# A change to a kernel

A Trainium2 kernel in raw Bass. Each change is traced through the code before it is run; then its result is given, and at the end why.

## The inputs

The reference program's inputs, by name, type and shape:

~~~text
x: float32 [16, 256, 256]
ctx_1024: float32 [16, 256, 256]
L0_attn_in_proj_w: float32 [256, 544]
L0_attn_conv_w: float32 [4, 1, 544]
L0_attn_conv_b: float32 [544]
L0_attn_theta: float32 [1, 1, 32, 8, 4]
L0_attn_decay_slopes: float32 [28]
L0_attn_anchor_slopes: float32 [4]
L0_attn_score_scale: float32 [32]
L0_attn_deriv_logits: float32 [3]
L0_attn_norm_scale: float32 [64]
L0_attn_W_re: float32 [32, 8]
L0_attn_W_im: float32 [32, 8]
L0_attn_out_proj_w: float32 [256, 256]
L0_xattn_Wq: float32 [256, 256]
L0_xattn_bq: float32 [256]
L0_xattn_Wk: float32 [256, 256]
L0_xattn_bk: float32 [256]
L0_xattn_Wv: float32 [256, 256]
L0_xattn_bv: float32 [256]
L0_xattn_Wo: float32 [256, 256]
L0_xattn_bo: float32 [256]
L0_ffn_W_Q: float32 [256, 256]
L0_ffn_W_K: float32 [256, 256]
L0_ffn_W_O: float32 [256, 256]
L0_ffn_W_inv: float32 [256, 256]
L0_ffn_V_fwd: float32 [8, 256, 64]
L0_ffn_W_fwd: float32 [8, 256, 64]
L0_ffn_U_fwd: float32 [8, 256, 64]
L0_ffn_b_fwd: float32 [8, 256]
L0_ffn_V_inv: float32 [8, 256, 64]
L0_ffn_W_inv_exp: float32 [8, 256, 64]
L0_ffn_U_inv: float32 [8, 256, 64]
L0_ffn_b_inv: float32 [8, 256]
L0_ffn_router_w1: float32 [256, 256]
L0_ffn_router_b1: float32 [256]
L0_ffn_router_w2: float32 [8, 256]
L0_ffn_router_b2: float32 [8]
L0_ffn_alpha_bi: float32 []
L0_ffn_expert_bias: float32 [8]
~~~

## The kernel

This version passes the check below. Parts that the changes do not touch are left out, as marked.

~~~python
import concourse.bass as bass
from concourse import mybir
from contextlib import ExitStack
import math
import numpy as np
F32 = mybir.dt.float32
F32R = mybir.dt.float32r
I32 = mybir.dt.int32
ALU = mybir.AluOpType
ACT = mybir.ActivationFunctionType
AX = mybir.AxisListType
P = 128
B, L, D = 16, 256, 256
AT_CORR, AT_TOPK, AT_WEIGHTS, AT_APPLY, AT_BACK = 2, 3, 5, 5, 7
SEQ = 2
T = SEQ * L
NCHUNK = B // SEQ
NQ = T // P
DT = D // P
HEADS, HD, M, ANCHORS, TAPS = 32, 8, 4, 4, 4
NZ = 4
NS = SEQ * HEADS
XH, XD = 16, 16
TOPK = int(math.log(L + 1))
KEXP, R = 8, 64
NJ = 2 * KEXP * R // P
# ... lines 27 to 33 stand in the diff
        for n in names:
            kind, *which = n if isinstance(n, tuple) else (n,)
# ... lines 36 to 39 left out
    def tick(self, kind, *which):
        order = self.order[kind]
        assert order[self.next[kind] % len(order)] == which, (self.prefix, kind, which)
        self.next[kind] += 1
        return self.sem[kind], 1
    def at(self, i, kind, *which):
        order = self.order[kind]
        return self.sem[kind], i * len(order) + order.index(which) + 1
def each(kinds, over):
    return [(kind, n) for n in over for kind in kinds.split()]
# ... lines 50 to 60 stand in the diff
SPEC = ["qa", "qb", "ka", "kb", "va", "vb"]
PE_B = Steps("pe_b", each("xf cf ot out", range(2)) + SPEC + ["corr", "wt", "wf"])
# ... lines 63 to 67 left out
PE_C = Steps("pe_c", each("xT out", range(2)) + each("h", range(4)) + ["logit", "wT"] + each("w c x", range(NJ)))
ACT_C = Steps("act_c", each("xT", range(2)) + each("h", range(4)) + ["exp", "whigh", "wT"] + each("c", range(NJ)))
# ... lines 70 to 77 stand in the diff
BANK_C = {("xT", 0): 5, ("xT", 1): 6, ("h", 0): 7, ("h", 1): 5, ("h", 2): 6, ("h", 3): 7, ("logit",): 7,
          ("wT",): 7}
# ... lines 80 to 94 left out
def chunks(t, stages):
    return [t - n if 0 <= t - n < NCHUNK else None for n in range(stages)]
def is_first(i):
    return isinstance(i, int) and i == 0
def decoder_kernel(nc, x, ctx_in, in_proj, conv_w, conv_b, theta, decay, anchor, score, deriv, norm_sc,
# ... lines 100 to 103 left out
    with ctx:
        def sb(name, shape, dt=F32):
            return ctx.enter_context(nc.sbuf_tensor(name, shape, dt))
        def sem(name):
            return ctx.enter_context(nc.semaphore(name))
        ctx.enter_context(nc.allow_non_contiguous_dma("small weights, once"))
# ... lines 110 to 122 stand in the diff
        mask = sb("mask", [P, 2 * T], mybir.dt.bfloat16)
        wsr = sb("wsr", [P, DT, HEADS])
        cw = sb("cw", [P, NZ, TAPS])
        cb = sb("cb", [P, NZ])
        thn = sb("thn", [P, 2, M])
        sw = sb("sw", [NS, 6])
# ... lines 129 to 135 stand in the diff
        fdft = sb("fdft", [P, 2, L])
        fidft = sb("fidft", [P, 2, L])
# ... lines 138 to 156 left out
        zs = sb("zs", [NS, L])
        den = sb("den", [NS, L])
        pair = sb("pair", [P, L], F32R)
        sc = sb("sc", [P, 4, 2, T])
        sq = sb("sq", [P, 2, 2, T])
        acc = sb("acc", [P, 2, 2, T])
# ... lines 163 to 167 left out
        x2 = sb("x2", [P, NQ, D])
# ... lines 169 to 199 left out
        nkt = cum[:, 1, :].rearrange("p (t n) -> p t n", t=DT)
        rw2 = x2[0:KEXP, 0, :]
# ... lines 202 to 208 stand in the diff
        y8s = x1[0:HD, 3, 0:2 * M * HD].rearrange("p (c m n) -> p c m n", c=2, m=M)
        n8 = x1[0:HD, 3, 64:64 + 2 * M].rearrange("p (c m) -> p c m", c=2)
        ybase = x1[:, 2, 64:64 + 2 * M * HD]
# ... lines 212 to 215 left out
        ps = ctx.enter_context(nc.psum_tensor("ps", [P, 8, T], F32))
# ... lines 217 to 221 left out
        ready = sem("ready")
        made, folded = sem("made"), sem("folded")
# ... lines 224 to 227 left out
            return tok(ap, i).rearrange("b (h p) d -> p (b h) d", p=P)
        def bb(ap, shape):
# ... lines 230 to 240 stand in the diff
            k = b * HEADS
            LOADS_S += [(c32[k:k + HEADS, 0:4], conv_w[:, 0, 2 * D:].rearrange("a p -> p a")),
# ... lines 243 to 246 left out
        LOADS_S += [(y8[:, 0, :, :], w_re.rearrange("(h m) n -> h m n", m=M)),
                    (y8[:, 1, :, :], w_im.rearrange("(h m) n -> h m n", m=M)),
                    (n8[:, :, :], norm_sc.rearrange("(c h m) -> h c m", c=2, m=M)),
# ... lines 250 to 257 stand in the diff
            LOADS_X += [(bqk[:, n, :], src.rearrange("(a n) -> a n", a=1))]
        for dst, src in ((fq, f_q), (fk, f_k), (fo, f_o), (fi, f_inv), (fr, r_w1)):
            LOADS_RAW += [(dst, src.rearrange("(t p) n -> p t n", p=P))]
        for dst, src in list(zip(raw_v, (v_fwd, w_fwd, w_inv, v_inv))) + list(zip(raw_u, (u_fwd, u_inv))):
# ... lines 262 to 318 left out
        FOLD = ([("bo", 0)] + [(m, t) for m in ("ot", "it", "rt") for t in range(DT)] + [("w2", 0), ("bt", 0)]
                + [(m, t) for m in ("nq", "nk") for t in range(DT)]
                + [(m, br, t) for m in ("mv", "mw", "mr") for br in range(2) for t in range(DT)]
                + [("up", j) for j in range(NJ)] + [("bp", 0)])
# ... lines 323 to 325 left out
        def fold_part(u):
            if u is None:
                return range(FOLD_EARLY)
            return range(FOLD_EARLY + u * FOLD_STEP, min(FOLD_EARLY + (u + 1) * FOLD_STEP, len(FOLD)))
# ... lines 330 to 332 left out
        def _(pe):
# ... lines 334 to 430 left out
            def a_transpose(i, t):
# ... lines 432 to 436 left out
                last.then_inc(*PE_A.tick("xT", t))
            @staged
            def a_scores(i):
                o = free_a(i, "zs")
                pe.wait_ge(*ACT_A.at(i, "xT", 1))
                for b in range(SEQ):
                    for t in range(DT):
# ... lines 444 to 452 stand in the diff
                o = free_a(i, "pe", h)
                pe.wait_ge(*VEC_A.at(i, "plow"))
                pe.wait_ge(*ACT_A.at(i, "phigh"))
                spread_heads(o, h).then_inc(*PE_A.tick("pe", h))
            @staged
            def a_project(i, j):
                o = free_a(i, "z", j)
                pe.wait_ge(*ACT_A.at(i, "xT", 1))
                for t in range(DT):
# ... lines 462 to 477 stand in the diff
                for h in range(2):
                    pe.wait_ge(*VEC_A.at(i, "both", h))
# ... lines 480 to 483 left out
                last.then_inc(*PE_A.tick("S"))
            @staged
            def a_factor(i, h):
# ... lines 487 to 493 stand in the diff
                o = free_a(i, "out", n)
# ... lines 495 to 498 left out
                last.then_inc(*PE_A.tick("out", n))
            @staged
            def b_transform(i, name, t):
                src = cin if name == "cf" else x1
# ... lines 503 to 513 left out
            def b_spectrum(i, name):
# ... lines 515 to 529 left out
            def b_corr(i):
                o = free_b(i, "corr")
                pe.wait_ge(*VEC_B.at(i, "cb2"))
                for part in range(2):
                    last = mm(o[0:BH, 0:L], cspec[:, part, :], fidft[:, part, :], start=(part == 0), stop=(part == 1))
                last.then_inc(*PE_B.tick("corr"))
            @staged
            def b_wt(i):
# ... lines 538 to 574 left out
            def c_transpose(i, t):
                pe.wait_ge(*VEC_B.at(i, "norm", NQ - 1))
                o = free_c(i, "xT", t)
                for q in range(NQ):
                    last = nc.tensor.transpose(o[:, q * P:(q + 1) * P], x2[:, q, t * P:(t + 1) * P], ident)
                last.then_inc(*PE_C.tick("xT", t))
# ... lines 581 to 589 left out
            def c_logits(i):
# ... lines 591 to 600 left out
            def c_weights(i):
# ... lines 602 to 608 left out
            def c_running(i, j):
# ... lines 610 to 616 left out
            def c_own(i, j):
                br, c = j // 4, (j % 4) * P
                o = free_c(i, "x", j)
                for t in range(DT):
                    last = mm(o, mv[:, t, br, c:c + P], x2t[:, t, :], start=(t == 0), stop=(t == 1))
                last.then_inc(*PE_C.tick("x", j))
            @staged
            def c_spread(i, j):
                o = free_c(i, "w", j)
                pe.wait_ge(*VEC_C.at(i, "wlow"))
                mm(o, sel[:, j, :], wpair[:, :], start=True, stop=True).then_inc(*PE_C.tick("w", j))
            @staged
            def c_out(i, n):
                o = free_c(i, "out", n)
                pe.wait_ge(*VEC_C.at(i, "prod", NJ - 1))
                for q in range(2 * n, 2 * n + 2):
                    d = o[:, (q % 2) * D:(q % 2 + 1) * D]
                    for j in range(NJ):
                        mm(d, prod[:, j, q * P:(q + 1) * P], up[:, j, :], start=(j == 0), stop=False)
# ... lines 636 to 744 stand in the diff
        def _(act):
# ... lines 746 to 759 left out
            def fold(k):
# ... lines 761 to 763 left out
                if kind in ("w2", "bt"):
                    w = KEXP if kind == "w2" else 16
                    dst, src = (w2t[:, :, :] if kind == "w2" else bt), o[:, 0:DT * w].rearrange("p (t n) -> p t n", t=DT)
                elif kind in ("mv", "mw", "mr"):
                    w = D if kind == "mr" else KEXP * R
                    dst, src = {"mv": mv, "mw": mw, "mr": mr}[kind][:, t, name[1], :], o[:, 0:w]
                elif kind == "up":
                    dst, src = up[:, t, :], o[:, 0:D]
                elif kind == "bp":
                    dst, src = bp[:, :], o[0:16, 0:D]
                elif kind == "bo":
                    dst, src = bvo, o[0:1, 0:D]
                else:
                    dst, src = {"ot": fot, "it": fit, "rt": frt, "nq": nqt, "nk": nkt}[kind][:, t, :], o[:, 0:D]
# ... lines 778 to 792 left out
            def a_project(i, j):
# ... lines 794 to 810 left out
            def a_exp(i):
                tables(EXP_LN)
                act.wait_ge(*VEC_A.at(i, "expo"))
                A(zs[:, :], zs[:, :], ACT.Exp).then_inc(*ACT_A.tick("exp"))
                act.wait_ge(*ACT_A.at(i, "exp"))
                if not is_first(i):
                    act.wait_ge(*PE_A.at(i - 1, "fe", 1))
                A(pair[0:NS, :], zs[:, :], ACT.Copy).then_inc(*ACT_A.tick("phigh"))
            @staged
# ... lines 820 to 826 stand in the diff
            def a_gate(i, h):
                tables(SILU_SIN)
                act.wait_ge(*VEC_A.at(i, "tap", 2 + h, 0))
                A(zc[:, 2 + h, :], zc[:, 2 + h, :], ACT.Silu).then_inc(*ACT_A.tick("silu", h))
            @staged
            def a_guard(i):
                act.wait_ge(*VEC_A.at(i, "guard"))
                A(den[:, :], den[:, :], ACT.Square, scale=math.sqrt(EPS)).then_inc(*ACT_A.tick("e"))
            @staged
            def a_angles(i, u):
                tables(SILU_SIN)
                act.wait_ge(*VEC_A.at(i, "frac", u))
                A(hq[:, u % 2, :], frac[:, u % 2, :], ACT.Abs).then_inc(*ACT_A.tick("abs", u))
                if u >= 4:
                    pe_i, pe_u = i, u - 4
# ... lines 842 to 848 stand in the diff
                act.wait_ge(*ACT_A.at(i, "abs", u))
                A(sc[:, u % 4, 1, :], hq[:, u % 2, :], ACT.Sin, bias=quarter[:, 0:1], scale=-2.0 * math.pi)\
                    .then_inc(*ACT_A.tick("cos", u))
# ... lines 852 to 869 stand in the diff
            def a_norm(i):
                tables(EXP_LN)
                act.wait_ge(*VEC_A.at(i, "w"))
                A(den[:, :], den[:, :], ACT.Ln).then_inc(*ACT_A.tick("ln"))
                act.wait_ge(*ACT_A.at(i, "ln"))
                A(den[:, :], den[:, :], ACT.Exp, scale=-0.5).then_inc(*ACT_A.tick("f"))
                act.wait_ge(*ACT_A.at(i, "f"))
                act.wait_ge(*PE_A.at(i, "pe", 1))
                A(pair[0:NS, :], den[:, :], ACT.Copy).then_inc(*ACT_A.tick("fhigh"))
            @staged
            def b_transform(i, name, t):
# ... lines 881 to 887 left out
            def b_spectrum(i, name):
                k = SPEC.index(name)
                act.wait_ge(*PE_B.at(i, name))
                if k == 0 and not is_first(i):
                    act.wait_ge(*PE_B.at(i - 1, "ot", 1))
                A(qkv[:, k, :], ps[:, BANK_B[(name,)], :], ACT.Copy).then_inc(*ACT_B.tick(name))
            @staged
            def b_exp(i):
                tables(EXP_LN)
                act.wait_ge(*VEC_B.at(i, "negmax"))
                A(cor[:, 4, :], cor[:, 0, :], ACT.Exp, bias=sm[:, 8:9]).then_inc(*ACT_B.tick("exp"))
            @staged
            def b_wt(i):
                act.wait_ge(*PE_B.at(i, "wt"))
                A(wtt[:, :, :], ps[:, BANK_B[("wt",)], 0:2 * BH].rearrange("p (a b) -> p a b", a=2), ACT.Copy)\
                    .then_inc(*ACT_B.tick("wt"))
            @staged
            def b_back(i, t):
                act.wait_ge(*PE_B.at(i, "ot", t))
                if t == 0:
                    act.wait_ge(*VEC_B.at(i, "o"))
                A(spec[:, t, :], ps[:, BANK_B[("ot", t)], :], ACT.Copy).then_inc(*ACT_B.tick("ot", t))
            @staged
            def c_transpose(i, t):
                act.wait_ge(*PE_C.at(i, "xT", t))
                A(x2t[:, t, :], ps[:, BANK_C[("xT", t)], :], ACT.Copy).then_inc(*ACT_C.tick("xT", t))
            @staged
            def c_hidden(i, n):
# ... lines 916 to 922 left out
            def c_exp(i):
                tables(EXP_LN)
                act.wait_ge(*VEC_C.at(i, "sub"))
                A(lg[:, :, :], lg[:, :, :], ACT.Exp).then_inc(*ACT_C.tick("exp"))
            @staged
            def c_weights(i):
                act.wait_ge(*PE_C.at(i, "wT"))
                A(wT[:, :], ps[0:2 * KEXP, BANK_C[("wT",)], :], ACT.Copy).then_inc(*ACT_C.tick("wT"))
                A(wpair[0:2 * KEXP, :], ps[0:2 * KEXP, BANK_C[("wT",)], :], ACT.Copy).then_inc(*ACT_C.tick("whigh"))
            @staged
            def c_tile(i, j):
                act.wait_ge(*PE_C.at(i, "c", j))
                if j >= 2:
                    act.wait_ge(*VEC_C.at(i, "prod", j - 2))
# ... lines 937 to 1032 stand in the diff
            pool.wait_ge(ready, 2)
            @staged
            def rstd(i, k, VEC, OWN):
                pool.wait_ge(*VEC.at(i, "aggr", NQ - 1))
# ... lines 1037 to 1041 left out
            def turn(a, b, c, d):
                rstd(c, 1, VEC_B, POOL_B)
                rstd(d, 2, VEC_C, POOL_C)
                rstd(b, 0, VEC_A, POOL_A)
# ... lines 1046 to 1048 left out
        def _(dve):
# ... lines 1050 to 1097 left out
            link(V.tensor_copy(ybase, ps[:, 2, 0:2 * M * HD]))
            for c in range(2):
# ... lines 1100 to 1107 stand in the diff
                dve.wait_ge(w_raw, 16 * len(LOADS_RAW))
                link(V.tensor_copy(sel[:, :, :], selraw))
# ... lines 1110 to 1141 left out
            def a_conv(i, j):
                for tap in (2, 1, 0):
                    a_tap(i, j, tap)
# ... lines 1145 to 1160 left out
            def a_split(i):
# ... lines 1162 to 1167 left out
            def a_den(i):
                dve.wait_ge(*ACT_A.at(i, "exp"))
                if i > 0:
                    dve.wait_ge(*ACT_A.at(i - 1, "fhigh"))
                    dve.wait_ge(*VEC_A.at(i - 1, "flow"))
                V.tensor_tensor_scan(den[:, :], mask[0:NS, 1:2].broadcast_to([NS, L]), zs[:, :], 0.0, ALU.mult, ALU.add)\
                    .then_inc(*VEC_A.tick("den"))
                dve.wait_ge(*VEC_A.at(i, "den"))
# ... lines 1176 to 1182 stand in the diff
                    dve.wait_ge(*ACT_A.at(i, "cos", u - 2))
                elif i > 0:
                    dve.wait_ge(*ACT_A.at(i - 1, "cos", UNITS - 2 + u))
# ... lines 1186 to 1191 left out
            def a_poly(i, h):
                dve.wait_ge(*ACT_A.at(i, "p1", h))
                TT(g[:, h, :], g[:, h, :], zc[:, h, :], ALU.mult).then_inc(*VEC_A.tick("p2", h))
                dve.wait_ge(*VEC_A.at(i, "p2", h))
                dve.wait_ge(*PE_A.at(i, "pe", h))
                STT(g[:, h, :], g[:, h, :], dw[:, 0:1], ps[:, BANK_A[("pe", h)], :], ALU.add, ALU.mult)\
# ... lines 1198 to 1206 stand in the diff
            @staged
            def a_scan(i, u):
                flat = sc[:, u % 4, :, :].rearrange("p c t -> p (c t)")
                dve.wait_ge(*VEC_A.at(i, "mom", u))
                V.tensor_tensor_scan(flat, mask[:, 0:2 * T], flat, 0.0, ALU.mult, ALU.add)\
# ... lines 1212 to 1222 stand in the diff
            @staged
            def a_weight(i):
                dve.wait_ge(*PE_A.at(i, "S"))
                dve.wait_ge(*ACT_A.at(i, "e"))
                TT(den[:, :], ps[0:NS, BANK_A[("S",)], 0:L], den[:, :], ALU.add).then_inc(*VEC_A.tick("w"))
            @staged
            def a_factor(i):
                dve.wait_ge(*ACT_A.at(i, "fhigh"))
                dve.wait_ge(*PE_A.at(i, "pe", 1))
                TT(pair[NS:2 * NS, :], den[:, :], pair[0:NS, :].bitcast(F32), ALU.subtract)\
                    .then_inc(*VEC_A.tick("flow"))
            @staged
            def a_heads(i, h):
                dve.wait_ge(*PE_A.at(i, "fe", h))
                dve.wait_ge(*ACT_A.at(i, "silu", h))
# ... lines 1238 to 1244 stand in the diff
                dve.wait_ge(*VEC.at(i, "res", n))
                for q in range(2 * n, 2 * n + 2):
                    V.bn_stats(st[k][:, q, :], xs[:, q, :]).then_inc(*VEC.tick("stats", q))
            def ln_aggr(i, k, VEC):
                dve.wait_ge(*VEC.at(i, "stats", NQ - 1))
# ... lines 1250 to 1258 left out
            def a_residual(i, n):
                dve.wait_ge(*PE_A.at(i, "out", n))
# ... lines 1261 to 1265 left out
                ln_stats(i, 0, xs_a, VEC_A, n)
                if n == 1:
# ... lines 1268 to 1273 stand in the diff
                if not is_first(i):
                    dve.wait_ge(*VEC_B.at(i - 1, "norm", NQ - 1))
                ln_apply(i, 0, xs_a, x1, VEC_A, POOL_A)
            @staged
            def b_products(i):
                dve.wait_ge(*ACT_B.at(i, "kb"))
                dve.wait_ge(*PE_B.at(i, "vb"))
# ... lines 1281 to 1284 left out
            def b_heads(i):
# ... lines 1286 to 1297 left out
            def b_topk(i):
# ... lines 1299 to 1383 left out
            def c_normalise(i):
# ... lines 1385 to 1393 left out
            def c_split(i):
# ... lines 1395 to 1400 left out
            def c_scale(i, j):
                dve.wait_ge(*ACT_C.at(i, "c", j))
                dve.wait_ge(*PE_C.at(i, "w", j))
                TT(cs[:, j % 2, :], cs[:, j % 2, :], ps[:, BANK_C[("w", j)], :], ALU.mult).then_inc(*VEC_C.tick("cw", j))
            @staged
            def c_prod(i, j):
# ... lines 1407 to 1413 left out
            def c_residual(i, n):
# ... lines 1415 to 1418 left out
                ins.then_inc(*VEC_C.tick("res", n))
                ln_stats(i, 2, x2, VEC_C, n)
                if n == 1:
                    ln_aggr(i, 2, VEC_C)
            @staged
# ... lines 1424 to 1512 stand in the diff
    c = np.zeros((P, C_END), np.float32)
    p = np.arange(P)
    c[:, C_ID:C_ID + P] = np.eye(P)
    for h in range(2):
        c[:, C_HS + h * HEADS:C_HS + (h + 1) * HEADS] = 16 * h + p[:, None] // HD == np.arange(HEADS)[None, :]
# ... lines 1518 to 1524 stand in the diff
    c[:, C_M0] = p > 0
# ... lines 1526 to 1529 left out
    fwd = np.concatenate([np.cos(ang), np.sin(ang)], 1)
# ... lines 1531 to 1541 stand in the diff
    return {"consts": c, "dft": fwd.astype(np.float32), "idft": inv.astype(np.float32), "expand": e, "select": s}
# ... lines 1543 to 1565 left out
~~~

## The check

Each version is built for the chip and then run in the instruction-level simulator with its race detector on. The run must end, and the outputs must be finite and agree with the reference within bounds. A version can fail by a data race, a semaphore race, a deadlock, NaN or inf, wrong values, a read of memory that it has not written, or a refusal by the build. The simulator fills memory that was never written with NaN and refuses most reads of bytes that still belong to an earlier tile. The race detector takes semaphore waits and drains, with what follows from them, as order. Queue order serves between TensorE's matmuls and transposes, except in the row-tile case below; on another engine it does not order a compute instruction's write after an earlier compute instruction's read, whatever the distance. It also counts as data races, when nothing orders them, two engines on one PSUM bank and 32-partition quadrant, reads included; two matmuls from different row tiles of one tiling mode into one bank and quadrant; and two Pool instructions in which different Q7 cores both read or both write the same 16 partitions, the cores being counted from each operand's start partition. A wait on an engine's compute instruction covers its earlier compute instructions. Most reads of SBUF or PSUM bytes last written under another tensor's name are refused, padding included.

## Change 1, to the kernel above

~~~diff
--- before.py
+++ after.py
@@ -27,7 +27,7 @@
 UNITS = 2 * M
 EPS = 1e-5
 EXP_LN, SILU_SIN = "natural_log_exp_and_others", "silu_and_others"
-C_ID, C_HS, C_HM, C_POS, C_RN, C_M0, C_E8, C_SG, C_END = 0, 128, 192, 208, 464, 466, 468, 596, 598
+C_ID, C_HS, C_HM, C_POS, C_RN, C_M0, C_E8, C_SG, C_END = 0, 128, 192, 200, 456, 458, 460, 588, 590
 class Steps:
     def __init__(self, prefix, names):
         self.prefix, self.order = prefix, {}
@@ -50,11 +50,11 @@
 LAYER_NORM = each("res", range(2)) + each("stats aggr norm", range(NQ))
 Z_ORDER = [0, 1, 2, 3]
 PE_A = Steps("pe_a", each("xT", range(2)) + ["zs"] + each("z", Z_ORDER) + each("pe", range(2))
-             + each("y", range(UNITS)) + ["S"] + each("fe out", range(2)))
+             + each("y", range(M)) + ["S"] + each("fe out", range(2)))
 VEC_A = Steps("vec_a", [("tap", j, t) for j in Z_ORDER for t in (2, 1, 0)] + [("stap", t) for t in (2, 1, 0)]
               + ["clip", "expo", "plow", "den", "guard", "w", "flow"]
               + each("p2 g both gf y", range(2)) + each("turns frac mom scan", range(UNITS))
-              + [("acc", u) for u in range(UNITS) if u % M] + LAYER_NORM)
+              + [("acc", u) for u in range(2, UNITS)] + LAYER_NORM)
 ACT_A = Steps("act_a", each("xT silu p1", range(2)) + ["zs", "exp", "phigh", "e", "ln", "f", "fhigh"]
               + each("z", Z_ORDER) + each("abs cos sin sq", range(UNITS)))
 POOL_A = Steps("pool_a", ["var", "rstd"])
@@ -70,8 +70,10 @@
 POOL_C = Steps("pool_c", ["var", "rstd"])
 VEC_C = Steps("vec_c", ["cum", "logit", "max", "sub", "sum", "inv", "weight", "wlow"]
               + each("cw prod", range(NJ)) + LAYER_NORM)
-BANK_A = {("xT", 0): 2, ("xT", 1): 1, ("zs",): 2, ("z", 0): 1, ("out", 0): 0, ("out", 1): 0, ("pe", 0): 2, ("z", 1): 1, ("pe", 1): 2, ("z", 2): 0,
-          ("z", 3): 1, ("Y", 0): 2, ("Y", 1): 0, ("S",): 1, ("fe", 0): 1, ("fe", 1): 1}
+BANK_A = {("xT", 0): 2, ("xT", 1): 1, ("zs",): 2, ("z", 0): 1, ("out", 0): 0, ("out", 1): 0, ("z", 1): 0, ("pe", 0): 2, ("pe", 1): 2,
+          ("z", 2): 1, ("z", 3): 1, ("Y", 0): 2, ("Y", 1): 0, ("S",): 1, ("fe", 0): 1, ("fe", 1): 1}
+H = P // 2
+GATE = [(0, 2), (3, 1)]
 BANK_B = {("cf", 0): 3, ("cf", 1): 4, ("xf", 0): 3, ("xf", 1): 4, ("qa",): 3, ("qb",): 4, ("ka",): 3,
           ("kb",): 4, ("va",): 3, ("vb",): 4, ("corr",): 3, ("wt",): 4, ("wf",): 3, ("ot", 0): 4,
           ("ot", 1): 3, ("out", 0): 4, ("out", 1): 3}
@@ -110,13 +112,13 @@
         cst = sb("cst", [P, C_END])
         ident = cst[:, C_ID:C_ID + P]
         hsel = cst[:, C_HS:C_HS + 2 * HEADS].rearrange("p (h k) -> p h k", h=2)
-        headm = cst[:, C_HM:C_HM + 16]
+        headm = cst[:, C_HM:C_HM + H // HD]
         pos = cst[:, C_POS:C_POS + L]
         rn = cst[:, C_RN:C_RN + 2]
         m0, m1 = cst[:, C_M0:C_M0 + 1], cst[:, C_M0 + 1:C_M0 + 2]
         e8 = cst[0:HD, C_E8:C_E8 + P]
         sgn, off = cst[0:NS, C_SG:C_SG + 1], cst[0:NS, C_SG + 1:C_SG + 2]
-        psel = sb("psel", [P, 4, P], F32R)
+        psel = sb("psel", [P, 8, P], F32R)
         sel = sb("sel", [32 + 2 * KEXP, NJ, P], F32R)
         win = sb("win", [P, DT, NZ * P])
         wopj = sb("wopj", [P, DT, D])
@@ -129,7 +131,7 @@
         lt = sb("lt", [NS, L])
         quarter = sb("quarter", [P, 1])
         dw = sb("dw", [P, 4])
-        wy = sb("wy", [P, 2, M, P])
+        wy = sb("wy", [P, 2, M, H])
         wqs, wks, wvs, wos = (sb(n, [P, DT, D]) for n in ("wqs", "wks", "wvs", "wos"))
         bsel = sb("bsel", [32 + 2 * KEXP, 2, P], F32R)
         brow = sb("brow", [32 + 2 * KEXP, 3, D], F32R)
@@ -202,7 +204,7 @@
         selraw = cs[0:32 + 2 * KEXP, :, :].rearrange("p a (b n) -> p (a b) n", n=P)
         b16 = x2[0:2 * KEXP, 1, :]
         bt = x2[:, 2, 0:DT * 2 * KEXP].rearrange("p (t n) -> p t n", t=DT)
-        pselraw = acc[:, 0, 0, :].rearrange("p (k n) -> p k n", n=P)
+        pselraw = acc[:, 0, :, :].rearrange("p c (k n) -> p (c k) n", n=P)
         c32 = x1[0:NS, 0, 0:8]
         c32t = x1[0:NS, 1, 0:16]
         y8 = x1[0:HD, 2, 0:2 * M * HD].rearrange("p (c m n) -> p c m n", c=2, m=M)
@@ -230,11 +232,19 @@
             return ap.broadcast_to(shape)
         LOADS_S, LOADS_A, LOADS_X, LOADS_RAW = [], [], [], []
         LOADS_S += [(cst[:, :], consts), (pselraw, expand)]
-        LOADS_A += [(win[:, :, 0:2 * D], in_proj[:, 0:2 * D].rearrange("(t p) n -> p t n", p=P)),
+        LOADS_A += [(win[:, :, 0:D], in_proj[:, 0:D].rearrange("(t p) n -> p t n", p=P)),
                     (wsr[:, :, :], in_proj[:, 2 * D:2 * D + HEADS].rearrange("(t p) n -> p t n", p=P))]
-        for j in range(4):
+        for j in range(2):
             LOADS_A += [(cw[:, j, :], conv_w[:, 0, j * P:(j + 1) * P].rearrange("a p -> p a"))]
-        LOADS_A += [(cb[:, 0:4], conv_b[0:2 * D].rearrange("(t p) -> p t", p=P)),
+        for j in range(2):
+            for k, q in enumerate(GATE[j]):
+                c, rows_ = D + q * H, slice(k * H, (k + 1) * H)
+                LOADS_A += [(win[:, :, D + j * P + k * H:D + j * P + (k + 1) * H],
+                             in_proj[:, c:c + H].rearrange("(t p) n -> p t n", p=P)),
+                            (cw[rows_, 2 + j, :], conv_w[:, 0, c:c + H].rearrange("a p -> p a")),
+                            (cb[rows_, 2 + j:3 + j], conv_b[c:c + H].rearrange("(p a) -> p a", a=1))]
+                LOADS_X += [(wopj[rows_, j, :], out_proj[q * H:(q + 1) * H, :])]
+        LOADS_A += [(cb[:, 0:2], conv_b[0:D].rearrange("(t p) -> p t", p=P)),
                     (thn[:, :, :], theta[0, 0].rearrange("(t k) h m -> (k h) t m", t=2)),
                     ]
         for b in range(SEQ):
@@ -250,8 +260,7 @@
                     (dl[:, 0:3], deriv.rearrange("(a n) -> a n", a=1).broadcast_to([P, 3]))]
         for dst, src in ((wqs, wq), (wks, wk), (wvs, wv), (wos, wo)):
             LOADS_X += [(dst[:, :, :], src.rearrange("(t p) n -> p t n", p=P))]
-        LOADS_X += [(wopj[:, :, :], out_proj.rearrange("(t p) n -> p t n", p=P)),
-                    (fdft[:, :, :], dft.rearrange("(t p) n -> p t n", p=P)),
+        LOADS_X += [(fdft[:, :, :], dft.rearrange("(t p) n -> p t n", p=P)),
                     (fidft[:, :, :], idft.rearrange("t p n -> p t n")),
                     (borow, bo.rearrange("(a n) -> a n", a=1)), (bvcol, bv.rearrange("(t p) -> p t", p=P))]
         for n, src in enumerate((bq, bk)):
@@ -444,9 +453,9 @@
                         last = mm(o[b * HEADS:(b + 1) * HEADS, 0:L], wsr[:, t, :], xt[:, t, b * L:(b + 1) * L],
                                   start=(t == 0), stop=(t == DT - 1))
                 last.then_inc(*PE_A.tick("zs"))
-            def spread_heads(o, h):
+            def spread_heads(o, k):
                 for b in range(SEQ):
-                    last = mm(o[:, b * L:(b + 1) * L], psel[:, 2 * h + b, :], pair[:, :], start=True, stop=True)
+                    last = mm(o[:, b * L:(b + 1) * L], psel[:, 2 * k + b, :], pair[:, :], start=True, stop=True)
                 return last
             @staged
             def a_spread(i, h):
@@ -462,16 +471,19 @@
                     last = mm(o, win[:, t, j * P:(j + 1) * P], xt[:, t, :], start=(t == 0), stop=(t == DT - 1))
                 last.then_inc(*PE_A.tick("z", j))
             @staged
-            def a_sums(i, u):
-                h, m = divmod(u, M)
+            def a_sums(i, m):
                 if m == 0:
-                    free_a(i, "Y", h)
-                y = ps[:, BANK_A[("Y", h)], :]
-                pe.wait_ge(*VEC_A.at(i, "scan", u))
+                    free_a(i, "Y", 0)
+                    free_a(i, "Y", 1)
+                pe.wait_ge(*VEC_A.at(i, "scan", 2 * m))
+                pe.wait_ge(*VEC_A.at(i, "scan", 2 * m + 1))
                 for c in range(2):
-                    last = mm(y, wy[:, 1 - c, m, :], sc[:, u % 4, c, :], start=(m == 0 and c == 0),
-                              stop=(m == M - 1 and c == 1))
-                last.then_inc(*PE_A.tick("y", u))
+                    for h in range(2):
+                        for r in range(2):
+                            src, dst = slice(r * H, (r + 1) * H), slice((r ^ h) * H, ((r ^ h) + 1) * H)
+                            last = mm(ps[dst, BANK_A[("Y", r)], :], wy[src, 1 - c, m, :], sc[src, (2 * m + h) % 4, c, :],
+                                      start=(m == 0 and c == 0), stop=(m == M - 1 and c == 1))
+                last.then_inc(*PE_A.tick("y", m))
             @staged
             def a_squares(i):
                 o = free_a(i, "S")
@@ -487,7 +499,7 @@
                 o = free_a(i, "fe", h)
                 pe.wait_ge(*VEC_A.at(i, "flow"))
                 pe.wait_ge(*ACT_A.at(i, "fhigh"))
-                spread_heads(o, h).then_inc(*PE_A.tick("fe", h))
+                spread_heads(o, 2 + h).then_inc(*PE_A.tick("fe", h))
             @staged
             def a_out(i, n):
                 pe.wait_ge(*VEC_A.at(i, "y", 1))
@@ -636,109 +648,93 @@
                     last = mm(d, wT[:, q * P:(q + 1) * P], bp[:, :], start=False, stop=True)
                 last.then_inc(*PE_C.tick("out", n))
             def turn(a, b, c, d):
-                b_transform(c, "xf", 0)
-                c_hidden(d, 0)
-                c_hidden(d, 1)
-                c_hidden(d, 2)
-                c_hidden(d, 3)
-                b_transform(c, "xf", 1)
-                c_logits(d)
-                c_running(d, 0)
-                c_own(d, 0)
-                b_spectrum(c, "qa")
-                a_sums(b, 2)
-                if is_first(b):
-                    for k in fold_part(2):
-                        fold(k)
-                c_weights(d)
-                a_sums(b, 3)
-                if is_first(b):
-                    for k in fold_part(3):
-                        fold(k)
-                a_sums(b, 4)
-                if is_first(b):
-                    for k in fold_part(4):
-                        fold(k)
-                b_spectrum(c, "qb")
-                b_spectrum(c, "ka")
-                c_spread(d, 0)
-                b_spectrum(c, "kb")
-                b_spectrum(c, "va")
-                a_sums(b, 5)
-                if is_first(b):
-                    for k in fold_part(5):
-                        fold(k)
-                b_spectrum(c, "vb")
-                c_running(d, 1)
-                c_spread(d, 1)
-                a_sums(b, 6)
-                if is_first(b):
-                    for k in fold_part(6):
-                        fold(k)
-                c_own(d, 1)
-                a_sums(b, 7)
-                if is_first(b):
-                    for k in fold_part(7):
-                        fold(k)
-                a_squares(b)
-                c_running(d, 2)
-                c_spread(d, 2)
-                c_own(d, 2)
-                c_running(d, 3)
-                a_factor(b, 0)
-                c_spread(d, 3)
-                c_own(d, 3)
-                a_factor(b, 1)
-                b_corr(c)
-                c_running(d, 4)
+                b_out(c, 0)
+                b_out(c, 1)
+                c_out(d, 0)
+                c_out(d, 1)
+                a_out(b, 0)
+                a_out(b, 1)
                 a_transpose(a, 0)
-                c_spread(d, 4)
                 a_transpose(a, 1)
-                c_own(d, 4)
                 a_scores(a)
                 a_project(a, 0)
-                c_running(d, 5)
-                a_out(b, 0)
-                c_spread(d, 5)
-                b_wt(c)
-                c_own(d, 5)
-                b_wf(c)
-                c_running(d, 6)
-                c_spread(d, 6)
-                c_own(d, 6)
+                a_project(a, 1)
                 a_spread(a, 0)
-                c_running(d, 7)
-                a_project(a, 1)
-                b_back(c, 0)
-                c_spread(d, 7)
-                b_back(c, 1)
-                a_out(b, 1)
-                c_own(d, 7)
-                b_out(c, 0)
-                b_out(c, 1)
                 a_spread(a, 1)
                 a_project(a, 2)
                 a_project(a, 3)
                 if is_first(a):
                     for k in fold_part(None):
                         fold(k)
-                c_out(d, 0)
-                c_out(d, 1)
+                a_sums(a, 0)
+                if is_first(a):
+                    for k in [*fold_part(0), *fold_part(1)]:
+                        fold(k)
+                a_sums(a, 1)
+                if is_first(a):
+                    for k in [*fold_part(2), *fold_part(3)]:
+                        fold(k)
+                a_sums(a, 2)
+                if is_first(a):
+                    for k in [*fold_part(4), *fold_part(5)]:
+                        fold(k)
+                a_sums(a, 3)
+                if is_first(a):
+                    for k in [*fold_part(6), *fold_part(7)]:
+                        fold(k)
+                a_squares(a)
+                a_factor(a, 0)
+                a_factor(a, 1)
                 if is_first(b):
                     pe.wait_ge(folded, len(FOLD))
                     pe.wait_ge(ready, 2)
                 b_transform(b, "cf", 0)
-                a_sums(a, 0)
-                if is_first(a):
-                    for k in fold_part(0):
-                        fold(k)
                 b_transform(b, "cf", 1)
-                a_sums(a, 1)
-                if is_first(a):
-                    for k in fold_part(1):
-                        fold(k)
+                b_transform(b, "xf", 0)
+                b_transform(b, "xf", 1)
+                b_spectrum(b, "qa")
+                b_spectrum(b, "qb")
+                b_spectrum(b, "ka")
+                b_spectrum(b, "kb")
+                b_spectrum(b, "va")
+                b_spectrum(b, "vb")
+                b_corr(b)
+                b_wt(b)
+                b_wf(b)
+                b_back(b, 0)
+                b_back(b, 1)
                 c_transpose(c, 0)
                 c_transpose(c, 1)
+                c_hidden(c, 0)
+                c_hidden(c, 1)
+                c_hidden(c, 2)
+                c_hidden(c, 3)
+                c_logits(c)
+                c_running(c, 0)
+                c_own(c, 0)
+                c_weights(c)
+                c_spread(c, 0)
+                c_running(c, 1)
+                c_spread(c, 1)
+                c_own(c, 1)
+                c_running(c, 2)
+                c_spread(c, 2)
+                c_own(c, 2)
+                c_running(c, 3)
+                c_spread(c, 3)
+                c_own(c, 3)
+                c_running(c, 4)
+                c_spread(c, 4)
+                c_own(c, 4)
+                c_running(c, 5)
+                c_spread(c, 5)
+                c_own(c, 5)
+                c_running(c, 6)
+                c_spread(c, 6)
+                c_own(c, 6)
+                c_running(c, 7)
+                c_spread(c, 7)
+                c_own(c, 7)
             for t in range(NCHUNK + 3):
                 turn(*chunks(t, 4))
         @block.scalar
@@ -820,7 +816,7 @@
             def a_linear(i, h):
                 act.wait_ge(*VEC_A.at(i, "tap", h, 0))
                 if not is_first(i):
-                    act.wait_ge(*VEC_A.at(i - 1, "mom", M * h + M - 1))
+                    act.wait_ge(*VEC_A.at(i - 1, "mom", UNITS - 2 + h))
                 A(g[:, h, :], zc[:, h, :], ACT.Identity, bias=dw[:, 1:2], scale=dw[:, 2:3])\
                     .then_inc(*ACT_A.tick("p1", h))
             @staged
@@ -842,7 +838,7 @@
                 else:
                     pe_i, pe_u = i - 1, u + 4
                 if u >= 4 or i > 0:
-                    act.wait_ge(*PE_A.at(pe_i, "y", pe_u))
+                    act.wait_ge(*PE_A.at(pe_i, "y", pe_u // 2))
                     act.wait_ge(*ACT_A.at(pe_i, "sq", pe_u))
                 A(sc[:, u % 4, 0, :], frac[:, u % 2, :], ACT.Sin, scale=2.0 * math.pi)\
                     .then_inc(*ACT_A.tick("sin", u))
@@ -852,18 +848,17 @@
             @staged
             def a_squares(i, u):
                 act.wait_ge(*VEC_A.at(i, "scan", u))
-                h, m = divmod(u, M)
+                m, h = divmod(u, 2)
                 if m == 0:
                     dst = acc[:, h, :, :]
                     if not is_first(i):
                         act.wait_ge(*PE_A.at(i - 1, "S"))
                 else:
-                    dst = sq[:, u % 2, :, :]
-                    before_it = [v for v in range(UNITS) if v % M and v % 2 == u % 2 and v < u]
-                    if before_it:
-                        act.wait_ge(*VEC_A.at(i, "acc", before_it[-1]))
+                    dst = sq[:, h, :, :]
+                    if m > 1:
+                        act.wait_ge(*VEC_A.at(i, "acc", u - 2))
                     elif not is_first(i):
-                        act.wait_ge(*VEC_A.at(i - 1, "acc", UNITS - 1 if u % 2 else UNITS - 2))
+                        act.wait_ge(*VEC_A.at(i - 1, "acc", UNITS - 2 + h))
                 A(dst, sc[:, u % 4, :, :], ACT.Square, scale=1.0 / math.sqrt(2.0 * HD * M))\
                     .then_inc(*ACT_A.tick("sq", u))
             @staged
@@ -937,96 +932,96 @@
                 elif not is_first(i):
                     act.wait_ge(*VEC_C.at(i - 1, "prod", NJ - 2 + j))
                 A(cs[:, j % 2, :], ps[:, BANK_C[("c", j)], :], ACT.Copy).then_inc(*ACT_C.tick("c", j))
-            def turn(a, b, c, d):
-                b_spectrum(c, "qa")
-                a_angles(b, 6)
-                c_weights(d)
-                a_squares(b, 4)
-                if is_first(b):
-                    for k in fold_part(4):
-                        fold(k)
-                b_spectrum(c, "qb")
-                b_spectrum(c, "ka")
-                a_angles(b, 7)
-                a_squares(b, 5)
-                if is_first(b):
-                    for k in fold_part(5):
-                        fold(k)
-                b_spectrum(c, "kb")
-                b_spectrum(c, "va")
-                a_squares(b, 6)
-                if is_first(b):
-                    for k in fold_part(6):
-                        fold(k)
-                a_squares(b, 7)
-                if is_first(b):
-                    for k in fold_part(7):
-                        fold(k)
-                b_spectrum(c, "vb")
-                c_tile(d, 1)
-                a_norm(b)
-                c_tile(d, 2)
-                c_tile(d, 3)
+            def turn(a, b, c):
                 a_transpose(a, 0)
                 a_transpose(a, 1)
-                c_tile(d, 4)
-                b_exp(c)
                 a_scores(a)
+                a_exp(a)
                 a_project(a, 0)
-                a_exp(a)
-                c_tile(d, 5)
-                b_wt(c)
-                c_tile(d, 6)
+                a_project(a, 1)
                 a_linear(a, 0)
-                c_tile(d, 7)
-                a_project(a, 1)
-                b_back(c, 0)
-                b_back(c, 1)
+                a_linear(a, 1)
                 a_angles(a, 0)
                 a_angles(a, 1)
-                a_linear(a, 1)
                 a_project(a, 2)
                 a_project(a, 3)
                 if is_first(a):
                     for k in fold_part(None):
                         fold(k)
                 a_gate(a, 0)
-                b_transform(b, "cf", 0)
                 a_gate(a, 1)
+                a_guard(a)
                 a_angles(a, 2)
                 a_squares(a, 0)
                 if is_first(a):
                     for k in fold_part(0):
                         fold(k)
-                a_guard(a)
-                c_transpose(c, 0)
-                c_transpose(c, 1)
                 a_angles(a, 3)
                 a_squares(a, 1)
                 if is_first(a):
                     for k in fold_part(1):
                         fold(k)
                 a_angles(a, 4)
-                b_transform(b, "cf", 1)
-                c_hidden(c, 0)
-                c_hidden(c, 1)
-                b_transform(b, "xf", 0)
-                c_hidden(c, 2)
                 a_squares(a, 2)
                 if is_first(a):
                     for k in fold_part(2):
                         fold(k)
-                c_hidden(c, 3)
-                b_transform(b, "xf", 1)
                 a_angles(a, 5)
                 a_squares(a, 3)
                 if is_first(a):
                     for k in fold_part(3):
                         fold(k)
+                a_angles(a, 6)
+                a_squares(a, 4)
+                if is_first(a):
+                    for k in fold_part(4):
+                        fold(k)
+                a_angles(a, 7)
+                a_squares(a, 5)
+                if is_first(a):
+                    for k in fold_part(5):
+                        fold(k)
+                a_squares(a, 6)
+                if is_first(a):
+                    for k in fold_part(6):
+                        fold(k)
+                a_squares(a, 7)
+                if is_first(a):
+                    for k in fold_part(7):
+                        fold(k)
+                a_norm(a)
+                b_transform(b, "cf", 0)
+                b_transform(b, "cf", 1)
+                b_transform(b, "xf", 0)
+                b_transform(b, "xf", 1)
+                b_spectrum(b, "qa")
+                b_spectrum(b, "qb")
+                b_spectrum(b, "ka")
+                b_spectrum(b, "kb")
+                b_spectrum(b, "va")
+                b_spectrum(b, "vb")
+                b_exp(b)
+                b_wt(b)
+                b_back(b, 0)
+                b_back(b, 1)
+                c_transpose(c, 0)
+                c_transpose(c, 1)
+                c_hidden(c, 0)
+                c_hidden(c, 1)
+                c_hidden(c, 2)
+                c_hidden(c, 3)
                 c_exp(c)
+                c_weights(c)
                 c_tile(c, 0)
-            for t in range(NCHUNK + 3):
-                turn(*chunks(t, 4))
+                c_tile(c, 1)
+                c_tile(c, 2)
+                c_tile(c, 3)
+                c_tile(c, 4)
+                c_tile(c, 5)
+                c_tile(c, 6)
+                c_tile(c, 7)
+            for t in range(NCHUNK + 2):
+                turn(*chunks(t, 3))
         @block.gpsimd
         def _(pool):
             G = nc.gpsimd
@@ -1100,8 +1095,8 @@
                 for m in range(M):
                     k = (c * M + m) * HD
                     link(TT(wy[:, c, m, :].rearrange("p (k n) -> p k n", n=HD),
-                            ybase[:, k:k + HD].unsqueeze(1).broadcast_to([P, 16, HD]),
-                            headm.unsqueeze(2).broadcast_to([P, 16, HD]), ALU.mult))
+                            ybase[:, k:k + HD].unsqueeze(1).broadcast_to([P, H // HD, HD]),
+                            headm.unsqueeze(2).broadcast_to([P, H // HD, HD]), ALU.mult))
             V.memset(dw[:, 3:4], 0.0).then_inc(ready, 1)
             def biases():
                 dve.wait_ge(w_x, 16 * len(LOADS_X))
@@ -1176,7 +1171,7 @@
                 TS(den[:, :], den[:, :], 1e-4, None, ALU.max).then_inc(*VEC_A.tick("guard"))
             @staged
             def a_fraction(i, u):
-                h, m = divmod(u, M)
+                m, h = divmod(u, 2)
                 if m == 0:
                     dve.wait_ge(*VEC_A.at(i, "tap", h, 0))
                 if u >= 2:
@@ -1198,9 +1193,9 @@
                     .then_inc(*VEC_A.tick("g", h))
             @staged
             def a_moments(i, u):
-                h, s = u // M, u % 4
+                h, s = u % 2, u % 4
                 dve.wait_ge(*ACT_A.at(i, "cos", u))
-                if u % M == 0:
+                if u < 2:
                     dve.wait_ge(*VEC_A.at(i, "g", h))
                 TT(sc[:, s, :, :], sc[:, s, :, :], g[:, h, :].unsqueeze(1).broadcast_to([P, 2, T]), ALU.mult)\
                     .then_inc(*VEC_A.tick("mom", u))
@@ -1212,11 +1207,13 @@
                     .then_inc(*VEC_A.tick("scan", u))
             @staged
             def a_accumulate(i, u):
-                h, m = divmod(u, M)
+                m, h = divmod(u, 2)
                 dve.wait_ge(*ACT_A.at(i, "sq", u))
                 if m > 1:
-                    dve.wait_ge(*VEC_A.at(i, "acc", u - 1))
-                TT(acc[:, h, :, :], acc[:, h, :, :], sq[:, u % 2, :, :], ALU.add).then_inc(*VEC_A.tick("acc", u))
+                    dve.wait_ge(*VEC_A.at(i, "acc", u - 2))
+                else:
+                    dve.wait_ge(*ACT_A.at(i, "sq", h))
+                TT(acc[:, h, :, :], acc[:, h, :, :], sq[:, h, :, :], ALU.add).then_inc(*VEC_A.tick("acc", u))
                 if m == M - 1:
                     dve.wait_ge(*VEC_A.at(i, "acc", u))
                     TT(acc[:, h, 0, :], acc[:, h, 0, :], acc[:, h, 1, :], ALU.add).then_inc(*VEC_A.tick("both", h))
@@ -1238,7 +1235,7 @@
                 TT(zc[:, 2 + h, :], zc[:, 2 + h, :], ps[:, BANK_A[("fe", h)], :], ALU.mult)\
                     .then_inc(*VEC_A.tick("gf", h))
                 dve.wait_ge(*VEC_A.at(i, "gf", h))
-                dve.wait_ge(*PE_A.at(i, "y", M * h + M - 1))
+                dve.wait_ge(*PE_A.at(i, "y", M - 1))
                 TT(zc[:, 2 + h, :], zc[:, 2 + h, :], ps[:, BANK_A[("Y", h)], :], ALU.mult)\
                     .then_inc(*VEC_A.tick("y", h))
             def ln_stats(i, k, xs, VEC, n):
@@ -1268,6 +1265,8 @@
                     ln_aggr(i, 0, VEC_A)
             @staged
             def b_norm(i):
+                if i > 0:
+                    dve.wait_ge(*VEC_C.at(i - 1, "norm", NQ - 1))
                 ln_apply(i, 1, x1, x2, VEC_B, POOL_B)
             @staged
             def a_norm(i):
@@ -1424,89 +1423,89 @@
             def c_norm(i):
                 ln_apply(i, 2, x2, xs_c, VEC_C, POOL_C)
                 dve.wait_ge(*VEC_C.at(i, "norm", NQ - 1))
-            def turn(a, b, c, d, e):
-                c_residual(e, 1)
-                a_scan(b, 1)
-                c_norm(e)
-                b_norm(d)
-                a_norm(c)
-                a_moments(b, 2)
-                a_fraction(b, 4)
-                c_cum(d)
-                a_scan(b, 2)
-                a_accumulate(b, 1)
-                a_moments(b, 3)
-                a_fraction(b, 5)
-                a_scan(b, 3)
-                a_accumulate(b, 2)
-                c_softmax(d)
-                a_moments(b, 4)
-                c_normalise(d)
-                a_fraction(b, 6)
-                a_scan(b, 4)
-                a_accumulate(b, 3)
-                a_moments(b, 5)
-                a_fraction(b, 7)
-                a_scan(b, 5)
-                c_split(d)
-                a_moments(b, 6)
-                c_scale(d, 0)
-                a_scan(b, 6)
-                a_accumulate(b, 5)
-                a_moments(b, 7)
-                c_prod(d, 0)
-                a_scan(b, 7)
-                a_accumulate(b, 6)
-                a_accumulate(b, 7)
-                b_products(c)
-                c_scale(d, 1)
-                c_prod(d, 1)
-                a_weight(b)
-                b_heads(c)
-                c_scale(d, 2)
-                a_factor(b)
-                c_prod(d, 2)
-                a_heads(b, 0)
-                c_scale(d, 3)
-                c_prod(d, 3)
-                a_heads(b, 1)
-                b_topk(c)
-                c_scale(d, 4)
-                b_weight(c)
-                c_prod(d, 4)
+            def turn(a, b, c, d):
+                b_residual(c, 0)
+                b_residual(c, 1)
+                c_residual(d, 0)
+                c_residual(d, 1)
+                c_norm(d)
+                b_norm(c)
+                a_residual(b, 0)
+                a_residual(b, 1)
+                a_norm(b)
                 a_scores(a)
                 a_conv(a, 0)
-                c_scale(d, 5)
+                a_split(a)
+                a_den(a)
+                a_conv(a, 1)
                 a_fraction(a, 0)
-                c_prod(d, 5)
-                b_apply(c)
                 a_fraction(a, 1)
-                a_split(a)
-                b_mix(c)
-                c_scale(d, 6)
-                a_residual(b, 0)
-                a_den(a)
-                c_prod(d, 6)
-                a_conv(a, 1)
-                c_scale(d, 7)
                 a_poly(a, 0)
-                a_residual(b, 1)
-                c_prod(d, 7)
+                a_poly(a, 1)
                 a_moments(a, 0)
                 a_fraction(a, 2)
                 a_scan(a, 0)
+                a_moments(a, 1)
+                a_fraction(a, 3)
+                a_scan(a, 1)
                 a_conv(a, 2)
                 if is_first(a):
                     biases()
-                b_residual(c, 0)
                 a_conv(a, 3)
-                b_residual(c, 1)
-                c_residual(d, 0)
-                a_poly(a, 1)
-                a_moments(a, 1)
-                a_fraction(a, 3)
-            for t in range(NCHUNK + 4):
-                turn(*chunks(t, 5))
+                a_moments(a, 2)
+                a_fraction(a, 4)
+                a_scan(a, 2)
+                a_moments(a, 3)
+                a_fraction(a, 5)
+                a_scan(a, 3)
+                a_moments(a, 4)
+                a_fraction(a, 6)
+                a_scan(a, 4)
+                a_accumulate(a, 2)
+                a_moments(a, 5)
+                a_fraction(a, 7)
+                a_scan(a, 5)
+                a_accumulate(a, 3)
+                a_moments(a, 6)
+                a_scan(a, 6)
+                a_accumulate(a, 4)
+                a_moments(a, 7)
+                a_scan(a, 7)
+                a_accumulate(a, 5)
+                a_accumulate(a, 6)
+                a_accumulate(a, 7)
+                a_weight(a)
+                a_factor(a)
+                a_heads(a, 0)
+                a_heads(a, 1)
+                b_products(b)
+                b_heads(b)
+                b_topk(b)
+                b_weight(b)
+                b_apply(b)
+                b_mix(b)
+                c_cum(c)
+                c_softmax(c)
+                c_normalise(c)
+                c_split(c)
+                c_scale(c, 0)
+                c_prod(c, 0)
+                c_scale(c, 1)
+                c_prod(c, 1)
+                c_scale(c, 2)
+                c_prod(c, 2)
+                c_scale(c, 3)
+                c_prod(c, 3)
+                c_scale(c, 4)
+                c_prod(c, 4)
+                c_scale(c, 5)
+                c_prod(c, 5)
+                c_scale(c, 6)
+                c_prod(c, 6)
+                c_scale(c, 7)
+                c_prod(c, 7)
+            for t in range(NCHUNK + 3):
+                turn(*chunks(t, 4))
 SETUP_COL = 14
 SETUP_DERIV = 16
 def shape_constants():
@@ -1518,7 +1517,7 @@
     anchored = p % HEADS >= HEADS - ANCHORS
     c[:, C_SG] = np.where(anchored, -1.0, 1.0)
     c[:, C_SG + 1] = np.where(anchored, 0.0, -(L - 1.0))
-    c[:, C_HM:C_HM + 16] = p[:, None] // HD == np.arange(16)[None, :]
+    c[:, C_HM:C_HM + H // HD] = p[:, None] % H // HD == np.arange(H // HD)[None, :]
     c[:, C_POS:C_POS + L] = np.arange(L)
     c[:, C_RN] = 1.0 / (p + 1.0)
     c[:, C_RN + 1] = 1.0 / (p + P + 1.0)
@@ -1531,11 +1530,13 @@
     fwd[:, P] = (-1.0) ** np.arange(L)
     scale = np.where(np.arange(P) == 0, 1.0, 2.0)[:, None] / L
     inv = np.stack([fwd[:, 0:P].T * scale, fwd[:, P:].T * scale])
-    e = np.zeros((P, 4, P), np.float32)
+    e = np.zeros((P, 8, P), np.float32)
     s = np.zeros((32 + 2 * KEXP, NJ, P), np.float32)
     for h in range(2):
         for b in range(SEQ):
             e[:, 2 * h + b, :] = p[:, None] % (2 * HEADS) == b * HEADS + h * 16 + p[None, :] // HD
+            gate = np.concatenate([q * H + np.arange(H) for q in GATE[h]])
+            e[:, 4 + 2 * h + b, :] = p[:, None] % (2 * HEADS) == b * HEADS + gate[None, :] // HD
     for j in range(NJ):
         for first in (0, 32):
             s[first:first + 2 * KEXP, j, :] = np.arange(2 * KEXP)[:, None] == 2 * j + p[None, :] // R
~~~

### Trace

1. The diff, in order.
- Constants: `headm` shrinks from 16 to 8 columns, so later offsets fall by 8.
- `Steps`: PE "y" has 4 entries and "acc" runs over 2..7.
- `BANK_A`: z1 moves to bank 0 and z2 to bank 1. `GATE` and `H=64` are new.
- Buffers: `psel` has 8 slots, `wy` is 64 wide, and `pselraw` covers all of `acc[:,0]`.
- Loads: the gate columns of `win`, `cw`, `cb` and the rows of `wopj` are permuted by halves.
- PE: `a_sums` becomes four 64x64 matmuls per c, and "fe" uses `psel` 4..7.
- Units: u becomes 2m+h in the squares, fraction, moments and accumulate stages, with matching waits.
- `b_norm` gains a wait. All four `turn` orders printed are rewritten, except Pool's.
- `shape_constants`: `headm` and `e` follow.

2. Space and offsets. The offsets are 192+8=200, +256=456, +2=458, +2=460, +128=588, +2=590, matching the tuple. `psel` grows by 4·128·4 = 2048 B. `wy` shrinks by 2·4·64·4 = 2048 B. `cst` loses 32 B. `pselraw` is 2·512 = 1024 columns, which is 8·128 and equals `expand`.

3. Do row tiles collide in `a_sums`? `src` is half r and the bank is `("Y", r)`. Bank 2 therefore gets row tile 0 only, and bank 0 gets row tile 64 only. Destinations are (h0,r0) bank 2 rows 0-63; (h0,r1) bank 0 rows 64-127; (h1,r0) bank 2 rows 64-127; (h1,r1) bank 0 rows 0-63. The Trainium skill's PSUM page warns about different row tiles in one bank and quadrant; no such pair exists.

4. Do the starts clear each other? `start` is true at m=0, c=0 for each of the four. By that same page a first matmul clears the bank only on the quadrants it writes. In bank 2, h=0 clears quadrants 0-1 and h=1 clears 2-3. At m=0, c=1 all four accumulate. These are disjoint groups, each started once.

5. Values. Y0 holds feature quarters 0 (h0,r0) and 2 (h1,r0), which is `GATE[0]=(0,2)`. Y1 holds quarter 3 on rows 0-63 and 1 on rows 64-127, which is `GATE[1]=(3,1)`. `win`, `cw`, `cb` put quarter q at `D + j*P + k*H` and rows k·64; `wopj` takes the same rows; `e[:, 4+2h+b]` uses `gate//HD`, and "fe" reads index 2(2+h)+b = 4..7. `wy` needs a block of 8 within 64 rows, and `p % H // HD` gives it. `hsel` still works on natural-order `acc[:,h]`. Every gate-side operand carries one permutation.

6. Slots of `sc`. Unit u uses u%4. Sin for u=4 waits y index 0, which covers units 0,1. For u=7 it waits index 1 (units 2,3). For u=0 of chunk i it waits `pe_u=4`, y 2 of i-1, and for u=3 y 3. The square wait stays. `a_sums(m)` waits scans 2m and 2m+1 and reads slots 2m%4 and (2m+1)%4. These match.

7. `acc` and `sq`. Squares 0,1 write `acc[:,h]`. Square 2 writes `sq[:,0]` after acc 6 of i-1; square 4 waits acc 2; square 7 waits acc 5. `a_accumulate(2)` adds a wait on sq 0, then acc 4 waits acc 2. "both" ticks at u=6 and u=7 as h=0,1. `g[:,h]` is last read by mom 6+h, which `UNITS - 2 + h` names.

8. Could `zc[:,0]`, now read until unit 6 instead of 3, be overwritten early by `a_project(i+1,0)`? Its own waits are left out. ACT has already waited for frac 6 in `a_angles(i,6)`, and frac 6 follows turns 6 on DVE. That orders the overwrite.

9. Deadlock in the A stage, turn 0. ACT angles 4 needs y 0, so scan 1, so cos 1 and g 1. g 1 needs pe 1, whose bank 2 waits for g 0, and DVE runs poly 0 then 1. ACT gates need taps of conv 2,3, which DVE issues after scan 1 and before moments 2. Fold part 0 on ACT needs PE past sums 0, which needs scan 1. Fold 2 needs sums 1, so scan 3, so cos 3, which ACT has issued. Fold 4 needs scan 5 and cos 5, issued. Fold 6 needs scan 7: cos 7, issued earlier. Square 6 waits acc 4, after sq 4. No cycle.

10. Across turns. PE starts with the outs of c, d, b. DVE consumes c, d, then b, and Pool's rstd order is c, d, b. `c_norm(d)` finishes before `b_norm(c)`, so the new wait is met. `a_norm(b)` waits norm of c, just issued. PE "xf" of b follows. `b_back` needs "o", which DVE reaches after A. ACT's last chunk needs NCHUNK+2 turns, DVE and PE NCHUNK+3. Tick orders hold: taps 0,1,2,3, z 0..3, acc 2..7.

11. C order. ACT now does `c_weights` before `c_tile(0)`, while PE issues `c_running(0)`, `c_own(0)`, `c_weights`. Would wT's bank 7 be waiting for tile c 0? The banks of "c", "w", "x" are left out. If c 0 sat in bank 7 this would be a cycle; no printed line puts it there, and h1, h2 leave banks 5 and 6 free before the logits. This stays open.

12. wT is rewritten by ACT after PE "wT" of i, which follows `c_out(i-1)` on PE. The tensor engine page says matmuls complete in program order, so the read is over. PE's reads of `x2t` are covered the same way.

13. Bank 0: out(b), z1(a), Y1(a), then out of that chunk, which waits VEC "y" 1. `free_a` is left out; both Y banks are requested at m=0, before the first write.

14. Setup. `acc[:,1]` is now first written at unit 1 rather than 4, and `acc[:,0,1]` holds raw `expand`. Whether fold sources alias these is in omitted lines. `a_squares(0)` waits scan 0, itself far behind the use of `psel` by "pe". Fold outputs in `x2` and `cum` are overwritten only from turn 2, after PE's `folded` wait and its "cf" steps.

15. Weighing. No printed line gives a fault. The riskiest access is the pair of row tiles in `a_sums`, closed by the bank index `("Y", r)`. Residual risks are a cycle through the hidden C banks and an alias in `acc`. The forecast is a pass.

Verdict before the run: it passes the check (chance of passing: 80 in 100).

### Result

The version passed the check.

## Why change 1 passed

A near version failed with a data race:

~~~text
RaceCondition: Single-core race (core 0)
READ(x2) without proper synchronization with prior op WRITE(x2) which is DVE instruction #412, but this READ is only synchronized with DVE instructions through #411.
Prior Instruction I-6050 : DVE TensorScalarPtr wait:S[pool_b_rstd]>=2 out=[dt.float32@x2_set:[[1024, 128], [1, 256]]] in=[dt.float32@x1_set:[[1024, 128], [1, 256]], dt.float32@mvrb_set:[[8, 128], [1, 1]], dt.float32@rsb_set+4:[[8, 128], [1, 1]]] op0=AluOpType.subtract reverse0=False op1=AluOpType.mult reverse1=False apply_transpose=False is_tensor_scalar_addr=False is_scalar_tensor_tensor=False is_tensor_tensor_scan=False negate_second_output=False  update:S[vec_b_norm]++1
[cut]
~~~

From that version to this one (the hunks that bear on the fault; 5 others are left out):

~~~diff
--- before.py
+++ after.py
@@ -1266,4 +1266,6 @@
             @staged
             def b_norm(i):
+                if i > 0:
+                    dve.wait_ge(*VEC_C.at(i - 1, "norm", NQ - 1))
                 ln_apply(i, 1, x1, x2, VEC_B, POOL_B)
             @staged
@@ -1425,37 +1427,11 @@
                 b_residual(c, 0)
                 b_residual(c, 1)
-                b_norm(c)
                 c_residual(d, 0)
                 c_residual(d, 1)
                 c_norm(d)
+                b_norm(c)
                 a_residual(b, 0)
                 a_residual(b, 1)
                 a_norm(b)
-                c_cum(c)
-                c_softmax(c)
-                c_normalise(c)
-                c_split(c)
-                c_scale(c, 0)
-                c_prod(c, 0)
-                c_scale(c, 1)
-                c_prod(c, 1)
-                c_scale(c, 2)
-                c_prod(c, 2)
-                c_scale(c, 3)
-                c_prod(c, 3)
-                c_scale(c, 4)
-                c_prod(c, 4)
-                c_scale(c, 5)
-                c_prod(c, 5)
-                c_scale(c, 6)
-                c_prod(c, 6)
-                c_scale(c, 7)
-                c_prod(c, 7)
-                b_products(b)
-                b_heads(b)
-                b_topk(b)
-                b_weight(b)
-                b_apply(b)
-                b_mix(b)
                 a_scores(a)
                 a_conv(a, 0)
~~~

`x2` is shared by two stages of adjacent chunks. `b_norm(c)` fills it through `ln_apply(i, 1, x1, x2, VEC_B, POOL_B)`. `c_residual` and `c_norm` then use it: `ln_stats(i, 2, x2, VEC_C, n)` and `ln_apply(i, 2, x2, xs_c, VEC_C, POOL_C)`. In a turn, d is the chunk before c, so chunk d must be finished with `x2` before `b_norm(c)` writes.

Here DVE issues `c_residual(d, 0)`, `c_residual(d, 1)`, `c_norm(d)` and only then `b_norm(c)`. `c_norm` ends in `dve.wait_ge(*VEC_C.at(i, "norm", NQ - 1))`, so the reads are complete. The wait added in `b_norm` names the same event and restates it.

The near version issued `b_norm(c)` ahead of `c_residual(d, 0)`. Its message names the write as a `b_norm` instruction: `S[pool_b_rstd]>=2`, output `x2`, update `S[vec_b_norm]`. One rstd tick per chunk makes it chunk 1. The reader is cut; likely it is the residual read of chunk 0, which is ordered only through instruction #411. More waiting there would quiet the race yet leave chunk 1's data in `x2` (not run). The passing kernel before the change had `c_norm(e)` ahead of `b_norm(d)`.

The race rule comes from the message and the check; the chunk order comes from the code.

On a chip. No chip run of this version is shown, and a pass in the simulator leaves that open.

The trace in hindsight. The forecast was right. Step 10 decided it: "`c_norm(d)` finishes before `b_norm(c)`, so the new wait is met". It used this only to rule out a hang and did not say that `x2` still holds chunk d until then, the risk the near version shows. Steps 3 to 7 recount correctly. Steps 11, 13 and 14 rested on left-out lines: the C banks, `free_a` and the fold sources. The pass settles, for the simulator, the doubts left open in steps 11 and 14: no cycle through the hidden C banks and no harmful alias in `acc`.

To carry over. When a pipeline's turn order is rewritten, list each single buffer that one stage writes and the next updates, and check that the older chunk's last read is issued and waited for before the newer chunk's write.
